# Moving the expert-weight split off GpSimd and rescheduling the gate-row broadcast and modulation work in the first two steps

A Trainium2 kernel in raw Bass, reviewed for correctness before it was run.

## The reference

~~~python
import numpy as np
import jax
import jax.numpy as jnp
def _softmax(x, axis=-1):
    return jax.nn.softmax(x, axis=axis)
def _gelu(x):
    return jax.nn.gelu(x, approximate=True)
def _silu(x):
    return jax.nn.silu(x)
def _sigmoid(x):
    return jax.nn.sigmoid(x)
def _layernorm(x, axis=-1, eps=1e-05):
    m = jnp.mean(x, axis=axis, keepdims=True)
    v = jnp.var(x, axis=axis, keepdims=True)
    return (x - m) / jnp.sqrt(v + eps)
def _scatter_add(tgt, idx, src, axis=0):
    return tgt.at[idx].add(src)
def _segment_sum(src, seg, n):
    return jax.ops.segment_sum(src, seg, n)
kernel_name = 'mk_adaln_d1_jaxref_r8_1dbc68'
def setup_inputs(seed: int=0):
    np.random.seed(seed)
    _w = jnp.asarray
    def _L0_attn_setup():
        import jax, jax.numpy as jnp
        import numpy as np
        D_MODEL = 128
        NUM_HEADS = 16
        HEAD_DIM = D_MODEL // NUM_HEADS
        WINDOW_SIZE = 64
        SCALE = float(np.sqrt(HEAD_DIM))
        key = jax.random.key(seed)
        k1, k2, k3 = jax.random.split(key, 3)
        B, S = (4, 256)
        x = jax.random.normal(k1, (B, S, D_MODEL), dtype=jnp.float32)
        W_qkv = jax.random.normal(k2, (3 * D_MODEL, D_MODEL), dtype=jnp.float32) * (1.0 / np.sqrt(D_MODEL))
        W_o = jax.random.normal(k3, (D_MODEL, D_MODEL), dtype=jnp.float32) * (1.0 / np.sqrt(D_MODEL))
        return {'x': x, 'W_qkv': W_qkv, 'W_o': W_o}
    _L0_attn_in = _L0_attn_setup()
    def _L0_ffn_setup():
        import jax, jax.numpy as jnp
        import numpy as np
        H = 128
        I = 64
        E = 8
        TOPK = 2
        NGROUP = 4
        TOPKG = 2
        SCALE = 1.0
        B, S = (4, 128)
        def _gate(xf, gate_weight, bias):
            T = xf.shape[0]
            logits = xf @ gate_weight.T
            scores = jax.nn.sigmoid(logits)
            scores_for_choice = scores + bias[None, :]
            gsz = E // NGROUP
            grp = scores_for_choice.reshape(T, NGROUP, gsz)
            group_scores = jax.lax.top_k(grp, 2)[0].sum(-1)
            _, group_idx = jax.lax.top_k(group_scores, TOPKG)
            rows = jnp.arange(T)[:, None]
            group_mask = jnp.zeros((T, NGROUP), xf.dtype).at[rows, group_idx].set(1.0)
            score_mask = jnp.broadcast_to(group_mask[:, :, None], (T, NGROUP, gsz)).reshape(T, E)
            tmp_scores = jnp.where(score_mask > 0, scores_for_choice, 0.0)
            _, topk_idx = jax.lax.top_k(tmp_scores, TOPK)
            topk_weight = jnp.take_along_axis(scores, topk_idx, axis=1)
            if TOPK > 1:
                topk_weight = topk_weight / (topk_weight.sum(-1, keepdims=True) + 1e-20)
            topk_weight = topk_weight * SCALE
            return (topk_idx, topk_weight)
        key = jax.random.key(seed)
        k0, k1, k2, k3, k4 = jax.random.split(key, 5)
        return {'hidden_states': jax.random.normal(k0, (B, S, H), jnp.float32), 'gate_weight': jax.random.normal(k1, (E, H), jnp.float32) * (1.0 / np.sqrt(H)), 'e_score_correction_bias': jnp.zeros((E,), jnp.float32), 'gate_proj': jax.random.normal(k2, (E, I, H), jnp.float32) * 0.02, 'up_proj': jax.random.normal(k3, (E, I, H), jnp.float32) * 0.02, 'down_proj': jax.random.normal(k4, (E, H, I), jnp.float32) * 0.02}
    _L0_ffn_in = _L0_ffn_setup()
    _L0_c = _w((lambda *s: np.random.randn(*s).astype(np.float32) * 0.05)(8, 128))
    _L0_wmod = _w((lambda *s: np.random.randn(*s).astype(np.float32) * 0.05)(128, 6 * 128) * 128 ** (-0.5))
    _d = {'L0_attn_x': _L0_attn_in['x'], 'L0_attn_W_qkv': _L0_attn_in['W_qkv'], 'L0_attn_W_o': _L0_attn_in['W_o'], 'L0_ffn_gate_weight': _L0_ffn_in['gate_weight'], 'L0_ffn_e_score_correction_bias': _L0_ffn_in['e_score_correction_bias'], 'L0_ffn_gate_proj': _L0_ffn_in['gate_proj'], 'L0_ffn_up_proj': _L0_ffn_in['up_proj'], 'L0_ffn_down_proj': _L0_ffn_in['down_proj'], 'L0_c': _L0_c, 'L0_wmod': _L0_wmod}
    _x0 = _d['L0_attn_x']
    _d['L0_attn_x'] = jax.random.normal(jax.random.fold_in(jax.random.key(seed), 1), (8, 256, 128), dtype=_x0.dtype)
    del _x0
    return _d
def reference(L0_attn_x, L0_attn_W_qkv, L0_attn_W_o, L0_ffn_gate_weight, L0_ffn_e_score_correction_bias, L0_ffn_gate_proj, L0_ffn_up_proj, L0_ffn_down_proj, L0_c, L0_wmod):
    def _L0_attn_ref(x, W_qkv, W_o):
        import jax, jax.numpy as jnp
        import numpy as np
        D_MODEL = 128
        NUM_HEADS = 16
        HEAD_DIM = D_MODEL // NUM_HEADS
        WINDOW_SIZE = 64
        SCALE = float(np.sqrt(HEAD_DIM))
        B, S, _ = x.shape
        qkv = jnp.einsum('bsd,ed->bse', x, W_qkv)
        qkv = qkv.reshape(B, S, 3, NUM_HEADS, HEAD_DIM)
        qkv = jnp.transpose(qkv, (2, 0, 3, 1, 4))
        Q, K, V = (qkv[0], qkv[1], qkv[2])
        idx = jnp.arange(S)
        half = WINDOW_SIZE // 2
        mask = jnp.abs(idx[:, None] - idx[None, :]) <= half
        scores = jnp.einsum('bhqd,bhkd->bhqk', Q, K) / SCALE
        scores = jnp.where(mask[None, None], scores, -jnp.inf)
        attn = jax.nn.softmax(scores, axis=-1)
        out = jnp.einsum('bhqk,bhkd->bhqd', attn, V)
        out = jnp.transpose(out, (0, 2, 1, 3)).reshape(B, S, D_MODEL)
        return jnp.einsum('bsd,ed->bse', out, W_o)
    def _L0_ffn_ref(hidden_states, gate_weight, e_score_correction_bias, gate_proj, up_proj, down_proj):
        import jax, jax.numpy as jnp
        import numpy as np
        H = 128
        I = 64
        E = 8
        TOPK = 2
        NGROUP = 4
        TOPKG = 2
        SCALE = 1.0
        B, S = (4, 128)
        def _gate(xf, gate_weight, bias):
            T = xf.shape[0]
            logits = xf @ gate_weight.T
            scores = jax.nn.sigmoid(logits)
            scores_for_choice = scores + bias[None, :]
            gsz = E // NGROUP
            grp = scores_for_choice.reshape(T, NGROUP, gsz)
            group_scores = jax.lax.top_k(grp, 2)[0].sum(-1)
            _, group_idx = jax.lax.top_k(group_scores, TOPKG)
            rows = jnp.arange(T)[:, None]
            group_mask = jnp.zeros((T, NGROUP), xf.dtype).at[rows, group_idx].set(1.0)
            score_mask = jnp.broadcast_to(group_mask[:, :, None], (T, NGROUP, gsz)).reshape(T, E)
            tmp_scores = jnp.where(score_mask > 0, scores_for_choice, 0.0)
            _, topk_idx = jax.lax.top_k(tmp_scores, TOPK)
            topk_weight = jnp.take_along_axis(scores, topk_idx, axis=1)
            if TOPK > 1:
                topk_weight = topk_weight / (topk_weight.sum(-1, keepdims=True) + 1e-20)
            topk_weight = topk_weight * SCALE
            return (topk_idx, topk_weight)
        Bv, Sv, Hv = hidden_states.shape
        xf = hidden_states.reshape(-1, Hv).astype(jnp.float32)
        topk_idx, topk_weight = _gate(xf, gate_weight.astype(jnp.float32), e_score_correction_bias.astype(jnp.float32))
        y = jnp.zeros_like(xf)
        for e in range(E):
            combine_w = jnp.where(topk_idx == e, topk_weight, 0.0).sum(-1)
            g = xf @ gate_proj[e].T
            u = xf @ up_proj[e].T
            o = jax.nn.silu(g) * u @ down_proj[e].T
            y = y + combine_w[:, None] * o
        return y.reshape(Bv, Sv, Hv)
    x = L0_attn_x
    mod = (_silu(L0_c) @ L0_wmod).reshape(L0_c.shape[0], 6, 1, -1)
    sa, ca, ga, sb, cb, gb = (mod[:, 0], mod[:, 1], mod[:, 2], mod[:, 3], mod[:, 4], mod[:, 5])
    ga = (2 * (ga >= 0) - 1) * jnp.maximum(jnp.abs(ga), 0.25)
    gb = (2 * (gb >= 0) - 1) * jnp.maximum(jnp.abs(gb), 0.25)
    h = _layernorm(x, axis=-1) * (1 + ca) + sa
    x = x + ga * _L0_attn_ref(h, L0_attn_W_qkv, L0_attn_W_o)
    h = _layernorm(x, axis=-1) * (1 + cb) + sb
    x = x + gb * _L0_ffn_ref(h, L0_ffn_gate_weight, L0_ffn_e_score_correction_bias, L0_ffn_gate_proj, L0_ffn_up_proj, L0_ffn_down_proj)
    return x
_drawn_inputs = setup_inputs
def setup_inputs(seed=0):
    import zlib
    import numpy as np
    out = dict(_drawn_inputs(seed))
    spreads = {'L0_ffn_e_score_correction_bias': (0.0, 0.8)}
    factors = {'L0_ffn_gate_weight': 8.0,
     'L0_ffn_gate_proj': 8.0,
     'L0_ffn_up_proj': 8.0,
     'L0_ffn_down_proj': 8.0}
    for name, (base, spread) in spreads.items():
        noise = np.random.default_rng([zlib.crc32(name.encode()), seed]).standard_normal(out[name].shape)
        drawn = base * np.exp(spread * noise) if base else spread * noise
        out[name] = jnp.asarray(drawn.astype(out[name].dtype))
    for name, factor in factors.items():
        out[name] = (out[name] * factor).astype(out[name].dtype)
    return out
~~~

## The kernel before

This version passed the check below.

Parts that the change does not touch are left out, as marked.

~~~python
from contextlib import ExitStack
import numpy as np
import concourse.bass as bass
from concourse import mybir
ALU = mybir.AluOpType
ACT = mybir.ActivationFunctionType
AX = mybir.AxisListType
F32 = mybir.dt.float32
F32R = mybir.dt.float32r
BF16 = mybir.dt.bfloat16
B, S, D = 8, 256, 128
H, DH = 16, 8
KB = 32
NKB = S // KB
G = D // KB
NHG = H // G
PAIR = 2
NPAIR = NHG // PAIR
QT = 2
QBT = NKB // QT
CELLS = 3 * QBT
LIVE = CELLS - 1
PARTS = QT * NPAIR
NSRC = 128 // KB
VW = G * DH + G
OP = 64
XBUF = 4
E, I = 8, 64
NT = S // 128
EI = E * I
NC_ = EI // 128
NG, GSZ = 4, 2
TOPK = TOPKG = 2
EPS = 1e-5
GATE_MIN = 0.25
MASKED = -1e30
BANK = 512
COMPARE_STEPS = 4 + 2 + 1 + 1
ROUTE = COMPARE_STEPS + 1 + 4
GPAD, EPAD = NG - 1, E - 1
MODS = 6
SA, CA, GA, SB, CB, GB = range(MODS)
C_ID = 0
C_MASK = C_ID + 128
C_NI = C_MASK + 2 * KB
C_ONES = C_NI + KB
C_REP = C_ONES + 128
C_DEN = C_REP + 128
C_HEAD = C_DEN + G
C_END = C_HEAD + G
# ... lines 51 to 64 left out
def live(t):
    return 1 if t == 0 else 0
def key_blocks(t):
    for kb in range(max(0, t * QBT - 1), min(NKB, (t + 1) * QBT + 1)):
# ... lines 69 to 72 left out
def view(ap, dims):
    return bass.AP(ap.tensor, ap.offset, [list(ap.ap[0])] + [list(d) for d in dims])
def program(nc, x, wqkv, wo, gate_w, bias, w_gu, w_down, c_t, wmod, consts, out):
    with ExitStack() as ctx:
        def sb(name, shape, dt=F32):
            return ctx.enter_context(nc.sbuf_tensor(name, shape, dt))
        def sem(name):
            return ctx.enter_context(nc.semaphore(name))
# ... lines 81 to 83 left out
        bias_sb = sb("bias_sb", [128, NT, E])
        wgu_sb = sb("wgu_sb", [128, 2, EI])
        wd_sb = sb("wd_sb", [128, NC_, D])
        ct_sb = sb("ct_sb", [128, B])
# ... lines 88 to 118 left out
        h2_hi, h2_lo = sb("h2_hi", [128, S], F32R), sb("h2_lo", [128, S], F32R)
        w_hi, w_lo = sb("w_hi", [128, 2, EI], F32R), sb("w_lo", [128, 2, EI], F32R)
        ex = sb("ex", [128, NT, E])
        exp1, score, choice = (sb(n, [128, NT, E]) for n in ("exp1", "score", "choice"))
# ... lines 123 to 133 left out
        ps = ctx.enter_context(nc.psum_tensor("ps", [128, 8, BANK], F32))
        OB, W0, W1, W2 = 4, 5, 6, 7
        c_loaded, mod1_loaded, mod_loaded, consts_loaded, qkv_loaded, w_loaded = (
            sem("c_loaded"), sem("mod1_loaded"), sem("mod_loaded"), sem("consts_loaded"), sem("qkv_loaded"),
            sem("w_loaded"))
        mod1_ready = sem("mod1_ready")
        zeroed, silu_step, mod_step, consts_made = sem("zeroed"), sem("silu_step"), sem("mod_step"), sem("consts_made")
        w_parts = sem("w_parts")
        dens_made, pads_made, earlier_beats = sem("dens_made"), sem("pads_made"), sem("earlier_beats")
        tanh_c_ready, mod_ps, gate_ps, gate_row_ready = (
            sem("tanh_c_ready"), sem("mod_ps"), sem("gate_ps"), sem("gate_row_ready"))
        x_loaded = [sem(f"x_loaded{k}") for k in range(XBUF)]
        out_stored, last_ready, last_actw_ready = sem("out_stored"), sem("last_ready"), sem("last_actw_ready")
# ... lines 147 to 175 left out
        def up_banks(b, t):
            return {(B - 2, 1): (0, 1), (B - 1, 0): (2, 3), (B - 1, 1): (0, 1)}.get((b, t), (W0, W1))
        def down_bank(b, t):
            return {B - 2: OB, B - 1: 2 + t}.get(b, W1)
        def value_block(source, g):
            dst = v_bd[g * KB:(g + 1) * KB, source:source + 1, 0:1, g * DH:g * DH + 1]
# ... lines 182 to 186 left out
        def _(sp):
# ... lines 188 to 190 left out
            def store(b, tiles):
                src = out_sb if b < B - 1 else out_last
                sp.dma_start(out[b].rearrange("(t p) d -> p t d", p=128)[:, tiles], src[:, tiles])\
                  .then_inc(out_stored, 16)
# ... lines 195 to 206 left out
            load_x(1)
            for dst, src in ((wo_sb, wo), (gw_sb, gate_w), (bias_sb, bias), (wgu_sb, w_gu), (wd_sb, w_down)):
                sp.dma_start(dst[:], src).then_inc(w_loaded, 16)
            steps(step)
            sp.wait_ge(out_ready, B - 1)
# ... lines 212 to 215 left out
            sp.wait_ge(out_stored, 16 * (B - 1 + NT))
        @block.gpsimd
        def _(pool):
            def norm_scale(b, var, mv, veps, step_done, rs, used, ready):
                wait(pool, var, b, NT, NT)
                nc.gpsimd.tensor_scalar(veps[:], mv[:, :, 1], EPS, None, ALU.add).then_inc(step_done, 1)
                wait(pool, step_done, b, 1, 1)
                wait(pool, used, b, NT, 0)
                nc.gpsimd.tensor_tensor(rs[:], veps[:], minus_half[:], ALU.pow).then_inc(ready, 1)
            def scale_x(b):
                norm_scale(b, ln1_var, mv1, veps1, eps1_step, rstd1, xn1_ready, rstd1_ready)
            def scale_wo(i):
                pool.wait_ge(gate_row_ready, min(i // 2 + 1, 4))
                wait(pool, wo_ps, i, 1, 0)
                nc.gpsimd.tensor_tensor(wo_g[:], wo_sb[:], gate_row[:, i, 0, :], ALU.mult).then_inc(wog_ready, 1)
            def weigh_experts(b, t):
                wait(pool, cw_ready, b, 1, 1)
                wait(pool, act_ready, b, NT, t + 1)
                wait(pool, actt_ps, b, NT, 0)
                nc.gpsimd.tensor_tensor(
                    act_w[:, t, :].rearrange("p (e i) -> p e i", e=E),
                    act[:, t, :].rearrange("p (e i) -> p e i", e=E),
# ... lines 238 to 240 left out
            def low_part(i):
                wait(pool, h2_hi_ready, i, 1, 1)
                wait(pool, up_ps, i, NT, 0)
                nc.gpsimd.tensor_tensor(h2_lo[:], h2_t[:], h2_hi[:].bitcast(F32), ALU.subtract)\
                  .then_inc(h2_lo_ready, 1)
            def add_output(b):
                wait(pool, yg_ready, b, 1, 1)
                wait(pool, out_stored, b, 16, 0)
                nc.gpsimd.tensor_tensor(out_sb[:], y_g[:], x1[:, b % 2], ALU.add).then_inc(out_ready, 1)
            def step(i, pre, tail, ffn):
                if tail:
                    scale_wo(i - 1)
                if ffn:
                    weigh_experts(i - 2, 0)
                if tail:
                    scale_x1(i - 1)
                if pre and i > 0:
                    scale_x(i + 1)
                if ffn:
                    weigh_experts(i - 2, 1)
                if tail:
                    low_part(i - 1)
                if ffn:
                    add_output(i - 2)
            nc.gpsimd.memset(minus_half[:], -0.5).then_inc(zeroed, 1)
            nc.gpsimd.memset(v_bd[:], 0.0).then_inc(zeroed, 1)
            nc.gpsimd.memset(o_t[:], 0.0).then_inc(zeroed, 1)
            pool.wait_ge(zeroed, 3)
            scale_x(0)
            scale_x(1)
            pool.wait_ge(w_loaded, 5 * 16)
            nc.gpsimd.tensor_copy(w_hi[:], wgu_sb[:]).then_inc(w_parts, 1)
            pool.wait_ge(w_parts, 1)
            nc.gpsimd.tensor_tensor(w_lo[:], wgu_sb[:], w_hi[:].bitcast(F32), ALU.subtract).then_inc(w_parts, 1)
            steps(step)
            scale_wo(B - 1)
            weigh_experts(B - 2, 0)
            scale_x1(B - 1)
            weigh_experts(B - 2, 1)
            low_part(B - 1)
            weigh_experts(B - 1, 0)
            add_output(B - 2)
        @block.scalar
        def _(act_e):
            def modulate_x(b):
                wait(act_e, xt_ps, b, 1, 1)
                wait(act_e, v_ps, b, 1, 0)
                nc.scalar.activation(h_t[:], ps[:, W0, 0:S], ACT.Identity, scale=mod[:, CA, b:b + 1],
                                     bias=mod[:, SA, b:b + 1]).then_inc(h_ready, 1)
            def keep_q(b):
                wait(act_e, q_ps, b, 1, 1)
                wait(act_e, scores_ps, b, QT * NHG, 0)
                nc.scalar.activation(q_sb[:], ps[:, W0, 0:S], ACT.Copy).then_inc(q_ready, 1)
            def keep_v(b):
                wait(act_e, v_ps, b, 1, 1)
                wait(act_e, pv_ps, b, PARTS, 0)
                for source in range(NSRC):
                    for g in range(G):
                        dst, src = value_block(source, g)
                        last = nc.scalar.activation(dst, src, ACT.Copy)
                last.then_inc(v_ready, 1)
            def modulate_h2(i):
                wait(act_e, h2t_ps, i, 1, 1)
                wait(act_e, up_ps, i, NT, 0)
                nc.scalar.activation(h2_t[:], ps[:, W2, 0:S], ACT.Identity, scale=mod[:, CB, i:i + 1],
                                     bias=mod[:, SB, i:i + 1]).then_inc(h2_ready, 1)
                wait(act_e, h2_ready, i, 1, 1)
                nc.scalar.activation(h2_hi[:], h2_t[:], ACT.Copy).then_inc(h2_hi_ready, 1)
            def route_input(i):
                wait(act_e, logits_ps, i, 1, 1)
                wait(act_e, route_step, i, ROUTE, 0)
                nc.scalar.activation(ex[:].rearrange("p t e -> p (t e)"), ps[:, W2, 0:NT * E], ACT.Exp,
                                     scale=-1.0).then_inc(ex_ready, 1)
            def keep_gates(part):
                wait(act_e, gate_ps, part, 1, 1)
                nc.scalar.activation(gate_row[:, 2 * part:2 * part + 2].rearrange("p b w d -> p (b w d)"),
                                     ps[:, W2 if part == 1 else W1, :], ACT.Copy).then_inc(gate_row_ready, 1)
            def keep_on(i):
                wait(act_e, ont_ps, i, 1, 1)
                nc.scalar.activation(on_t[:], ps[:, W2, 0:S], ACT.Copy).then_inc(ont_ready, 1)
            def exponentials(i, t, pair):
                part = t * NPAIR + pair + 1
                wait(act_e, shifted_ps, i, PARTS, part)
                wait(act_e, pv_ps, i - 1, PARTS, part)
                hgs, cols = slice(pair * PAIR, (pair + 1) * PAIR), slice(live(t) * KB, (live(t) + LIVE) * KB)
                nc.scalar.activation(probs[:, t, hgs, cols], ps[:, hgs, cols], ACT.Exp,
                                     scale=float(DH) ** -0.5).then_inc(probs_ready, 1)
            def keep_o(i):
                wait(act_e, pv_ps, i, PARTS, PARTS)
                wait(act_e, ot_ps, i, 1, 0)
                for p0 in (0, OP):
                    nc.scalar.activation(o_t[p0:p0 + VW].rearrange("p a q -> p (a q)"), ps[p0:p0 + VW, OB, :],
                                         ACT.Copy).then_inc(o_ready, 1)
            def tanh_gate(b, t):
                wait(act_e, up_ps, b, NT, t + 1)
                wait(act_e, gate_a_ready, b, NT, t)
                nc.scalar.activation(tanh_g[:], ps[:, up_banks(b, t)[0], :], ACT.Tanh, scale=0.5).then_inc(tanh_ready, 1)
            def keep_act_t(b, t):
                wait(act_e, actt_ps, b, NT, t + 1)
                nc.scalar.activation(act_t[:, t].rearrange("p c n -> p (c n)"), ps[:, W0 + t, :],
                                     ACT.Copy).then_inc(actt_ready, 1)
            def step(i, pre, tail, ffn):
                if tail:
                    keep_o(i - 1)
                if ffn:
                    tanh_gate(i - 2, 0)
                if tail:
                    keep_on(i - 1)
                if i < 2:
                    keep_gates(2 * i)
                exponentials(i, 0, 0)
                exponentials(i, 0, 1)
                if i < 2:
                    keep_gates(2 * i + 1)
                if i > 0:
                    keep_v(i)
                if ffn:
                    tanh_gate(i - 2, 1)
                if tail:
                    modulate_h2(i - 1)
                if i < 2:
                    modulate_x(i + 1)
                if ffn:
                    keep_act_t(i - 2, 0)
                if ffn:
                    keep_act_t(i - 2, 1)
                if tail:
                    route_input(i - 1)
                exponentials(i, 1, 0)
                if pre and i >= 2:
                    modulate_x(i + 1)
                exponentials(i, 1, 1)
                if pre:
                    keep_q(i + 1)
            act_e.dma_start(ct_sb[:], c_t).then_inc(c_loaded, 16)
            nc.scalar.preload_act_table(ACT.Exp)
            act_e.wait_ge(c_loaded, 16)
            nc.scalar.activation(ct_t[:], ct_sb[:], ACT.Tanh, scale=0.5).then_inc(tanh_c_ready, 1)
            act_e.wait_ge(mod1_ready, 2)
            modulate_x(0)
            act_e.wait_ge(zeroed, 3)
            keep_q(0)
            keep_v(0)
            steps(step)
            keep_o(B - 1)
            tanh_gate(B - 2, 0)
            keep_on(B - 1)
            tanh_gate(B - 2, 1)
            keep_act_t(B - 2, 0)
            modulate_h2(B - 1)
            route_input(B - 1)
            keep_act_t(B - 2, 1)
            tanh_gate(B - 1, 0)
            tanh_gate(B - 1, 1)
            keep_act_t(B - 1, 0)
            keep_act_t(B - 1, 1)
        @block.tensor
        def _(pe):
            def transpose_norm(b, bank, xn, ready, done):
                wait(pe, ready, b, NT, NT)
                for t in range(NT):
                    last = nc.tensor.transpose(ps[:, bank, t * 128:(t + 1) * 128], xn[:, t, :], ident)
                last.then_inc(done, 1)
            def transpose_x(b):
                wait(pe, actt_ready, b - 3, NT, 1)
                transpose_norm(b, W0, xn1, xn1_ready, xt_ps)
            def project_qk(b):
                wait(pe, h_ready, b, 1, 1)
                if b == 1:
                    pe.wait_ge(gate_row_ready, 2)
                wait(pe, ex_ready, b - 2, 1, 1)
                nc.tensor.matmul(ps[:, W2, 0:S], wqkv_sb[:, 1], h_t[:], start=True, stop=True).then_inc(k_ps, 1)
                nc.tensor.matmul(ps[:, W0, 0:S], wqkv_sb[:, 0], h_t[:], start=True, stop=True).then_inc(q_ps, 1)
            def project_v(b):
                wait(pe, h_ready, b, 1, 1)
                wait(pe, o_ready, b - 1, 2, 2)
                for t in range(NT):
                    last = nc.tensor.matmul(ps[:, OB, t * D:(t + 1) * D], h_t[:, t * 128:(t + 1) * 128],
                                            wqkv_sb[:, 2], start=True, stop=True)
                last.then_inc(v_ps, 1)
            def scores(i, t):
                if t == 0:
                    wait(pe, k_ready, i, 1, 1)
                    wait(pe, q_ready, i, 1, 1)
                wait(pe, probs_ready, i, PARTS, t * NPAIR)
                for n, (kb, lo, hi) in enumerate(key_blocks(t)):
                    for hg in range(NHG):
                        rows = slice(hg * KB, (hg + 1) * KB)
                        at = cell(t, kb, hi) * KB
                        nc.tensor.matmul(
                            view(ps[:, hg, at:at + 1], [[(QBT - 1) * KB, hi - lo + 1], [1, KB]]),
                            k_bd[rows, kb].rearrange("p g k -> p (g k)"),
                            view(q_sb[rows, hi * KB:hi * KB + 1], [[-KB, hi - lo + 1], [1, KB]]),
                            start=(n == 0), stop=False, skip_group_check=True)
                for hg in range(NHG):
                    rows = slice(hg * KB, (hg + 1) * KB)
                    nc.tensor.matmul(
                        view(ps[:, hg, 0:1], [[2 * QBT * KB, 2], [KB, QBT], [1, KB]]), rep_bf[rows],
                        view(mask_bf[rows, 0, 0:1], [[KB, 2], [0, QBT], [1, KB]]),
                        start=False, stop=False, skip_group_check=True).then_inc(scores_ps, 1)
            def subtract_max(i, t, pair):
                wait(pe, shift_ready, i, PARTS, t * NPAIR + pair + 1)
                for hg in range(pair * PAIR, (pair + 1) * PAIR):
                    last = nc.tensor.matmul(ps[:, hg, 0:CELLS * KB], quad_ones[:],
                                            view(shift[:, hg, 0:1], [[0, 3], [1, QBT * KB]]),
                                            start=False, stop=True, skip_group_check=True)
                last.then_inc(shifted_ps, 1)
            def weigh_values(i, t, pair):
                wait(pe, probs_ready, i, PARTS, t * NPAIR + pair + 1)
                if t == 0 and pair == 0:
                    wait(pe, v_ready, i, 1, 1)
                for n, (kb, lo, hi) in enumerate(key_blocks(t)):
                    for g in range(PAIR):
                        hg = pair * PAIR + g
                        p0, c0 = OP * g, S * pair
                        at = cell(t, kb, lo) * KB
                        last = nc.tensor.matmul(ps[p0:p0 + VW, OB, c0 + lo * KB:c0 + (hi + 1) * KB], v_bd[:, kb, hg, :],
                                                view(probs[:, t, hg, at:at + 1], [[-(QBT - 1) * KB, hi - lo + 1], [1, KB]]),
                                                start=(t == 0 and pair == 0 and n == 0),
                                                stop=(t == QT - 1 and kb == NKB - 1), skip_group_check=True)
                last.then_inc(pv_ps, 1)
            def logits(b):
                if b == 0:
                    pe.wait_ge(w_loaded, 5 * 16)
                wait(pe, h2_ready, b, 1, 1)
                for t in range(NT):
                    last = nc.tensor.matmul(ps[:, W2, t * E:(t + 1) * E], h2_t[:, t * 128:(t + 1) * 128],
                                            gw_sb[:], start=True, stop=True)
                last.then_inc(logits_ps, 1)
            def up(b, t):
                if t == 0:
                    if b + 2 < B:
                        wait(pe, q_ready, b + 2, 1, 1)
                    if b == 0:
                        pe.wait_ge(w_parts, 2)
                        pe.wait_ge(gate_row_ready, 4)
                    wait(pe, h2_hi_ready, b, 1, 1)
                    wait(pe, h2_lo_ready, b, 1, 1)
                    if b < B - 1:
                        wait(pe, yg_ready, b - 1, 1, 1)
                    else:
                        wait(pe, probs_ready, b, PARTS, PARTS)
                elif b < B - 2:
                    wait(pe, act_ready, b, NT, t)
                elif b == B - 2:
                    wait(pe, probs_ready, B - 1, PARTS, PARTS - 1)
                else:
                    wait(pe, act_ready, B - 2, NT, NT)
                tok = slice(t * 128, (t + 1) * 128)
                for w in range(2):
                    bank = up_banks(b, t)[w]
                    nc.tensor.matmul(ps[:, bank, :], h2_hi[:, tok], w_hi[:, w], start=True, stop=False)
                    nc.tensor.matmul(ps[:, bank, :], h2_hi[:, tok], w_lo[:, w], start=False, stop=False)
                    last = nc.tensor.matmul(ps[:, bank, :], h2_lo[:, tok], w_hi[:, w], start=False, stop=True)
                last.then_inc(up_ps, 1)
            def transpose_act(b, t):
                if b == B - 1 and t == 1:
                    pe.wait_ge(last_actw_ready, 1)
                else:
                    wait(pe, actw_ready, b, NT, t + 1)
                if b < B - 1:
                    wait(pe, act_ready, b, NT, NT if b < B - 2 else 1)
                else:
                    wait(pe, actt_ready, b - 1, NT, NT)
                for c in range(NC_):
                    last = nc.tensor.transpose(ps[:, W0 + t, c * 128:(c + 1) * 128],
                                               act_w[:, t, c * 128:(c + 1) * 128], ident)
                last.then_inc(actt_ps, 1)
            def down(b, t):
                wait(pe, actt_ready, b, NT, NT if b < B - 2 else t + 1)
                for c in range(NC_):
                    last = nc.tensor.matmul(ps[:, down_bank(b, t), t * D:(t + 1) * D], act_t[:, t, c, :],
                                            wd_sb[:, c, :], start=(c == 0), stop=(c == NC_ - 1))
                last.then_inc(down_ps, 1)
            def transpose_o(i):
                wait(pe, o_ready, i, 2, 2)
# ... lines 517 to 519 left out
                for t in range(NT):
                    for pair in range(2):
                        at = (t * 2 + pair) * 128
                        last = nc.tensor.transpose(ps[:, W2, at:at + OP + VW], o_t[:, pair, t * 128:(t + 1) * 128],
                                                   con[0:OP + VW, C_ID:C_ID + OP + VW])
                last.then_inc(ot_ps, 1)
            def transpose_on(i):
                wait(pe, on_ready, i, 1, 1)
                for t in range(NT):
                    last = nc.tensor.transpose(ps[:, W2, t * 128:(t + 1) * 128], o_n[:, t, :], ident)
                last.then_inc(ont_ps, 1)
            def output_projection(i):
                wait(pe, ont_ready, i, 1, 1)
                wait(pe, wog_ready, i, 1, 1)
                for t in range(NT):
                    last = nc.tensor.matmul(ps[:, W2, t * D:(t + 1) * D], on_t[:, t * 128:(t + 1) * 128],
                                            wo_g[:], start=True, stop=True)
                last.then_inc(wo_ps, 1)
            def transpose_x1(i):
                wait(pe, x1_ready, i, 1, 1)
                transpose_norm(i, W2, xn2, xn2_ready, h2t_ps)
            def modulation(js, bank):
                for j in js:
                    last = nc.tensor.matmul(ps[:, bank, j * B:(j + 1) * B], wm_sb[:, j * D:(j + 1) * D], silu_c[:],
                                            start=True, stop=True)
                last.then_inc(mod_ps, 1)
            def gates_part(part):
                if part == 0:
                    pe.wait_ge(mod_step, 6)
                if part >= 2:
                    pe.wait_ge(gate_row_ready, 1 if part == 2 else 3)
                for n in range(4):
                    last = nc.tensor.matmul(ps[:, W2 if part == 1 else W1, n * D:(n + 1) * D],
                                            view(gates[:, n % 2, 2 * part + n // 2:2 * part + n // 2 + 1], [[0, 128]]),
                                            ident, start=True, stop=True)
                last.then_inc(gate_ps, 1)
            def step(i, pre, tail, ffn):
                scores(i, 0)
                if i == 0:
                    pe.wait_ge(mod_loaded, 16)
                    modulation((GA, SB, CB, GB), W2)
                if tail:
                    transpose_o(i - 1)
                if i > 0:
                    project_v(i)
                if ffn:
                    up(i - 2, 0)
                if tail:
                    transpose_on(i - 1)
                if i < 2:
                    gates_part(2 * i)
                subtract_max(i, 0, 0)
                subtract_max(i, 0, 1)
                if i < 2:
                    gates_part(2 * i + 1)
                if tail:
                    output_projection(i - 1)
                if ffn:
                    up(i - 2, 1)
                scores(i, 1)
                weigh_values(i, 0, 0)
                weigh_values(i, 0, 1)
                if tail:
                    transpose_x1(i - 1)
                if i < 2:
                    transpose_x(i + 1)
                if ffn:
                    transpose_act(i - 2, 0)
                if ffn:
                    transpose_act(i - 2, 1)
                if tail:
                    logits(i - 1)
                subtract_max(i, 1, 0)
                subtract_max(i, 1, 1)
                if pre and i >= 2:
                    transpose_x(i + 1)
                if ffn:
                    down(i - 2, 0)
                if ffn:
                    down(i - 2, 1)
                if pre:
                    project_qk(i + 1)
                weigh_values(i, 1, 0)
                weigh_values(i, 1, 1)
            pe.wait_ge(silu_step, 2)
            pe.wait_ge(mod1_loaded, 16)
            modulation((SA, CA), W1)
            pe.wait_ge(consts_loaded, 16)
            transpose_x(0)
            pe.wait_ge(qkv_loaded, 16)
            project_qk(0)
            project_v(0)
            pe.wait_ge(consts_made, 4)
            pe.wait_ge(dens_made, 1)
            steps(step)
# ... lines 615 to 632 left out
        def _(dve):
# ... lines 634 to 639 left out
            def normalise(b, xs, mv, rs, rs_ready, xn, ready):
                wait(dve, rs_ready, b, 1, 1)
                for t in range(NT):
                    nc.vector.tensor_scalar(xn[:, t, :], xs[:, t, :], mv[:, t, 0:1], rs[:, t:t + 1],
                                            ALU.subtract, ALU.mult).then_inc(ready, 1)
            def norm1(b):
                wait(dve, x_loaded[b % XBUF], b // XBUF, 16, 16)
                norm_stats(b, x_sb[:, b % XBUF], stats1, ln1_stat, mv1, ln1_var)
            def norm1_apply(b):
                wait(dve, xt_ps, b, 1, 0)
                normalise(b, x_sb[:, b % XBUF], mv1, rstd1, rstd1_ready, xn1, xn1_ready)
            def keep_k(b):
                wait(dve, k_ps, b, 1, 1)
                wait(dve, scores_ps, b, QT * NHG, 0)
                nc.vector.tensor_tensor(k_bd[:], view(ps[:, W2, 0:1], [[KB, NKB], [0, G], [1, KB]]),
                                        view(con[:, C_HEAD:C_HEAD + 1], [[0, NKB], [1, G], [0, KB]]),
                                        ALU.mult).then_inc(k_ready, 1)
# ... lines 657 to 734 left out
            def normalise_o(i):
                wait(dve, ot_ps, i, 1, 1)
                nc.vector.reciprocal(
                    rden[:].rearrange("p t (a g) -> p (t a) g", g=G),
                    view(ps[:, W2, G * DH:G * DH + 1], [[OP, NT * NHG], [1, G]])).then_inc(rden_ready, 1)
                wait(dve, rden_ready, i, 1, 1)
                nc.vector.tensor_tensor(
                    o_n[:].rearrange("p t (a g d) -> p (t a) g d", a=NHG, g=G),
                    view(ps[:, W2, 0:1], [[OP, NT * NHG], [DH, G], [1, DH]]),
                    view(rden[:, 0, 0:1], [[G, NT * NHG], [1, G], [0, DH]]), ALU.mult).then_inc(on_ready, 1)
            def residual(i):
                wait(dve, wo_ps, i, 1, 1)
                wait(dve, out_ready, i - 2, 1, 1)
                nc.vector.tensor_tensor(x1[:, i % 2], ps[:, W2, 0:NT * D].rearrange("p (t d) -> p t d", t=NT),
                                        x_sb[:, i % XBUF], ALU.add).then_inc(x1_ready, 1)
            def norm2(i):
                wait(dve, x1_ready, i, 1, 1)
                norm_stats(i, x1[:, i % 2], stats2, ln2_stat, mv2, ln2_var)
            def gate_output(b):
                wait(dve, down_ps, b, NT, NT)
                wait(dve, out_ready, b, 1, 0)
                nc.vector.tensor_tensor(
                    y_g[:], ps[:, down_bank(b, 0), 0:NT * D].rearrange("p (t d) -> p t d", t=NT),
                    view(gate_row[:, b, 1, :], [[0, NT], [1, D]]), ALU.mult).then_inc(yg_ready, 1)
            def finish_output(t):
                b = B - 1
                wait(dve, down_ps, b, NT, t + 1)
                nc.vector.tensor_tensor(y_last[:, t], ps[:, down_bank(b, t), t * D:(t + 1) * D],
                                        gate_row[:, b, 1, :], ALU.mult).then_inc(yg_ready, 1)
                dve.wait_ge(yg_ready, B + t)
                nc.vector.tensor_tensor(out_last[:, t], y_last[:, t], x1[:, b % 2, t], ALU.add)\
                  .then_inc(last_ready, 1)
            def apply_norm2(i):
                wait(dve, h2t_ps, i, 1, 0)
                normalise(i, x1[:, i % 2], mv2, rstd2, rstd2_ready, xn2, xn2_ready)
            def finish_modulation():
                dve.wait_ge(mod_ps, 2)
                nc.vector.tensor_copy(mod[:, GA:].rearrange("p m b -> p (m b)"), ps[:, W2, GA * B:MODS * B])\
                  .then_inc(mod_step, 1)
                dve.wait_ge(mod_step, 1)
                nc.vector.tensor_scalar(mod[:, CB, :], mod[:, CB, :], 1.0, None, ALU.add).then_inc(mod_step, 1)
                nc.vector.tensor_scalar(gsign[:], mod[:, GA::3, :], 0.0, 2.0, ALU.is_ge, ALU.mult).then_inc(mod_step, 1)
                nc.vector.scalar_tensor_tensor(out=gabs[:], in0=mod[:, GA::3, :], scalar=-1.0, in1=mod[:, GA::3, :],
                                               op0=ALU.mult, op1=ALU.max).then_inc(mod_step, 1)
                dve.wait_ge(mod_step, 4)
                nc.vector.tensor_scalar(gsize[:], gabs[:], GATE_MIN, None, ALU.max).then_inc(mod_step, 1)
                dve.wait_ge(mod_step, 5)
                nc.vector.scalar_tensor_tensor(out=gates[:], in0=gsign[:], scalar=-1.0, in1=gsize[:],
                                               op0=ALU.add, op1=ALU.mult).then_inc(mod_step, 1)
            def step(i, pre, tail, ffn):
                block_max(i, 0)
                if i == 0:
                    finish_modulation()
                if tail:
                    normalise_o(i - 1)
                row_maximum(i, 0)
                if ffn:
                    activate(i - 2, 0)
                if tail:
                    residual(i - 1)
                    norm2(i - 1)
                if pre and i > 0:
                    norm1(i + 1)
                block_max(i, 1)
                if tail:
                    apply_norm2(i - 1)
                if ffn:
                    activate(i - 2, 1)
                if pre and i > 0:
                    norm1_apply(i + 1)
                row_maximum(i, 1)
                if tail:
                    route_compare(i - 1)
                if pre:
                    keep_k(i + 1)
                if ffn:
                    gate_output(i - 2)
                if tail:
                    route_weights(i - 1)
            dve.memset(blkmax[:], -3e38).then_inc(consts_made, 1)
            dve.memset(gsum[:], -3e38).then_inc(pads_made, 1)
            dve.memset(allowed[:], -3e38).then_inc(pads_made, 1)
            norm1(0)
            dve.wait_ge(tanh_c_ready, 1)
            nc.vector.scalar_tensor_tensor(out=silu2_c[:], in0=ct_t[:], scalar=1.0, in1=ct_sb[:],
                                           op0=ALU.add, op1=ALU.mult).then_inc(silu_step, 1)
            dve.wait_ge(silu_step, 1)
            nc.vector.tensor_scalar(silu_c[:], silu2_c[:], 0.5, None, ALU.mult).then_inc(silu_step, 1)
            norm1_apply(0)
            dve.wait_ge(mod_ps, 1)
            nc.vector.tensor_copy(mod[:, SA, :], ps[:, W1, SA * B:(SA + 1) * B]).then_inc(mod1_ready, 1)
            nc.vector.tensor_scalar(mod[:, CA, :], ps[:, W1, CA * B:(CA + 1) * B], 1.0, None, ALU.add)\
              .then_inc(mod1_ready, 1)
            dve.wait_ge(consts_loaded, 16)
            nc.vector.tensor_copy(rep_bf[:], con[:, C_REP:C_REP + 128]).then_inc(consts_made, 1)
            nc.vector.tensor_copy(mask_bf[:].rearrange("p a q -> p (a q)"),
                                  con[:, C_MASK:C_MASK + 2 * KB]).then_inc(consts_made, 1)
            nc.vector.tensor_copy(quad_ones[:], con[:, C_ONES:C_ONES + 128]).then_inc(consts_made, 1)
            dve.wait_ge(zeroed, 3)
            nc.vector.tensor_copy(view(v_bd[:, 0, 0, G * DH:G * DH + 1], [[VW, NKB * NHG], [1, G]]),
                                  view(con[:, C_DEN:C_DEN + 1], [[0, NKB * NHG], [1, G]])).then_inc(dens_made, 1)
            keep_k(0)
            norm1(1)
            norm1_apply(1)
            steps(step)
            normalise_o(B - 1)
            activate(B - 2, 0)
            residual(B - 1)
            norm2(B - 1)
            activate(B - 2, 1)
            apply_norm2(B - 1)
            route_compare(B - 1)
            activate(B - 1, 0)
            route_weights(B - 1)
            activate(B - 1, 1)
            wait(dve, act_ready, B - 1, NT, NT)
            wait(dve, cw_ready, B - 1, 1, 1)
            nc.vector.tensor_tensor(
                act_w[:, 1, :].rearrange("p (e i) -> p e i", e=E), act[:, 1, :].rearrange("p (e i) -> p e i", e=E),
                view(cw[:, 1, :], [[1, E], [0, I]]), ALU.mult).then_inc(last_actw_ready, 1)
            gate_output(B - 2)
            for t in range(NT):
                finish_output(t)
def launch_inputs(a):
# ... lines 859 to 872 left out
def kernel(**inputs):
# ... lines 874 to 877 left out
    aps = {k: nc.dram_tensor(k, v.shape, F32, kind="ExternalInput").ap() for k, v in arrays.items()}
    out = nc.dram_tensor("out", (B, S, D), F32, kind="ExternalOutput").ap()
# ... lines 880 to 882 left out
~~~

## The change

The change shortens the start of the pipeline. The high part of the gate/up weights is now made on ScalarE in step 0 and the low part on VectorE, so GpSimd enters its step loop without a large copy and subtract. The four gate-row broadcasts all go through bank W1 and are placed after the x transpose and after the second softmax shift, off the path to the first exponentials. `finish_modulation` and `norm1_apply(1)` move behind `row_maximum(0, 0)` so that the first softmax is not held up by them.

~~~diff
--- before.py
+++ after.py
@@ -267,12 +267,8 @@
             nc.gpsimd.memset(o_t[:], 0.0).then_inc(zeroed, 1)
             pool.wait_ge(zeroed, 3)
             scale_x(0)
             scale_x(1)
-            pool.wait_ge(w_loaded, 5 * 16)
-            nc.gpsimd.tensor_copy(w_hi[:], wgu_sb[:]).then_inc(w_parts, 1)
-            pool.wait_ge(w_parts, 1)
-            nc.gpsimd.tensor_tensor(w_lo[:], wgu_sb[:], w_hi[:].bitcast(F32), ALU.subtract).then_inc(w_parts, 1)
             steps(step)
             scale_wo(B - 1)
             weigh_experts(B - 2, 0)
             scale_x1(B - 1)
@@ -313,9 +309,13 @@
                                      scale=-1.0).then_inc(ex_ready, 1)
             def keep_gates(part):
                 wait(act_e, gate_ps, part, 1, 1)
                 nc.scalar.activation(gate_row[:, 2 * part:2 * part + 2].rearrange("p b w d -> p (b w d)"),
-                                     ps[:, W2 if part == 1 else W1, :], ACT.Copy).then_inc(gate_row_ready, 1)
+                                     ps[:, W1, :], ACT.Copy).then_inc(gate_row_ready, 1)
+            def split_weights():
+                act_e.wait_ge(w_loaded, 5 * 16)
+                nc.scalar.activation(w_hi[:].rearrange("p w e -> p (w e)"), wgu_sb[:].rearrange("p w e -> p (w e)"),
+                                     ACT.Copy).then_inc(w_parts, 1)
             def keep_on(i):
                 wait(act_e, ont_ps, i, 1, 1)
                 nc.scalar.activation(on_t[:], ps[:, W2, 0:S], ACT.Copy).then_inc(ont_ready, 1)
             def exponentials(i, t, pair):
@@ -345,22 +345,21 @@
                 if ffn:
                     tanh_gate(i - 2, 0)
                 if tail:
                     keep_on(i - 1)
-                if i < 2:
-                    keep_gates(2 * i)
                 exponentials(i, 0, 0)
                 exponentials(i, 0, 1)
-                if i < 2:
-                    keep_gates(2 * i + 1)
                 if i > 0:
                     keep_v(i)
                 if ffn:
                     tanh_gate(i - 2, 1)
                 if tail:
                     modulate_h2(i - 1)
                 if i < 2:
                     modulate_x(i + 1)
+                    keep_gates(2 * i)
+                if i == 0:
+                    split_weights()
                 if ffn:
                     keep_act_t(i - 2, 0)
                 if ffn:
                     keep_act_t(i - 2, 1)
@@ -369,8 +368,10 @@
                 exponentials(i, 1, 0)
                 if pre and i >= 2:
                     modulate_x(i + 1)
                 exponentials(i, 1, 1)
+                if i < 2:
+                    keep_gates(2 * i + 1)
                 if pre:
                     keep_q(i + 1)
             act_e.dma_start(ct_sb[:], c_t).then_inc(c_loaded, 16)
             nc.scalar.preload_act_table(ACT.Exp)
@@ -405,10 +406,8 @@
                 wait(pe, actt_ready, b - 3, NT, 1)
                 transpose_norm(b, W0, xn1, xn1_ready, xt_ps)
             def project_qk(b):
                 wait(pe, h_ready, b, 1, 1)
-                if b == 1:
-                    pe.wait_ge(gate_row_ready, 2)
                 wait(pe, ex_ready, b - 2, 1, 1)
                 nc.tensor.matmul(ps[:, W2, 0:S], wqkv_sb[:, 1], h_t[:], start=True, stop=True).then_inc(k_ps, 1)
                 nc.tensor.matmul(ps[:, W0, 0:S], wqkv_sb[:, 0], h_t[:], start=True, stop=True).then_inc(q_ps, 1)
             def project_v(b):
@@ -545,12 +544,12 @@
                 last.then_inc(mod_ps, 1)
             def gates_part(part):
                 if part == 0:
                     pe.wait_ge(mod_step, 6)
-                if part >= 2:
-                    pe.wait_ge(gate_row_ready, 1 if part == 2 else 3)
+                if part > 0:
+                    pe.wait_ge(gate_row_ready, part)
                 for n in range(4):
-                    last = nc.tensor.matmul(ps[:, W2 if part == 1 else W1, n * D:(n + 1) * D],
+                    last = nc.tensor.matmul(ps[:, W1, n * D:(n + 1) * D],
                                             view(gates[:, n % 2, 2 * part + n // 2:2 * part + n // 2 + 1], [[0, 128]]),
                                             ident, start=True, stop=True)
                 last.then_inc(gate_ps, 1)
             def step(i, pre, tail, ffn):
@@ -565,14 +564,10 @@
                 if ffn:
                     up(i - 2, 0)
                 if tail:
                     transpose_on(i - 1)
-                if i < 2:
-                    gates_part(2 * i)
                 subtract_max(i, 0, 0)
                 subtract_max(i, 0, 1)
-                if i < 2:
-                    gates_part(2 * i + 1)
                 if tail:
                     output_projection(i - 1)
                 if ffn:
                     up(i - 2, 1)
@@ -582,16 +577,19 @@
                 if tail:
                     transpose_x1(i - 1)
                 if i < 2:
                     transpose_x(i + 1)
+                    gates_part(2 * i)
                 if ffn:
                     transpose_act(i - 2, 0)
                 if ffn:
                     transpose_act(i - 2, 1)
                 if tail:
                     logits(i - 1)
                 subtract_max(i, 1, 0)
                 subtract_max(i, 1, 1)
+                if i < 2:
+                    gates_part(2 * i + 1)
                 if pre and i >= 2:
                     transpose_x(i + 1)
                 if ffn:
                     down(i - 2, 0)
@@ -766,8 +764,11 @@
                   .then_inc(last_ready, 1)
             def apply_norm2(i):
                 wait(dve, h2t_ps, i, 1, 0)
                 normalise(i, x1[:, i % 2], mv2, rstd2, rstd2_ready, xn2, xn2_ready)
+            def split_low():
+                dve.wait_ge(w_parts, 1)
+                nc.vector.tensor_tensor(w_lo[:], wgu_sb[:], w_hi[:].bitcast(F32), ALU.subtract).then_inc(w_parts, 1)
             def finish_modulation():
                 dve.wait_ge(mod_ps, 2)
                 nc.vector.tensor_copy(mod[:, GA:].rearrange("p m b -> p (m b)"), ps[:, W2, GA * B:MODS * B])\
                   .then_inc(mod_step, 1)
@@ -782,13 +783,14 @@
                 nc.vector.scalar_tensor_tensor(out=gates[:], in0=gsign[:], scalar=-1.0, in1=gsize[:],
                                                op0=ALU.add, op1=ALU.mult).then_inc(mod_step, 1)
             def step(i, pre, tail, ffn):
                 block_max(i, 0)
+                if tail:
+                    normalise_o(i - 1)
+                row_maximum(i, 0)
                 if i == 0:
                     finish_modulation()
-                if tail:
-                    normalise_o(i - 1)
-                row_maximum(i, 0)
+                    norm1_apply(1)
                 if ffn:
                     activate(i - 2, 0)
                 if tail:
                     residual(i - 1)
@@ -806,8 +808,10 @@
                 if tail:
                     route_compare(i - 1)
                 if pre:
                     keep_k(i + 1)
+                if i == 0:
+                    split_low()
                 if ffn:
                     gate_output(i - 2)
                 if tail:
                     route_weights(i - 1)
@@ -834,9 +838,8 @@
             nc.vector.tensor_copy(view(v_bd[:, 0, 0, G * DH:G * DH + 1], [[VW, NKB * NHG], [1, G]]),
                                   view(con[:, C_DEN:C_DEN + 1], [[0, NKB * NHG], [1, G]])).then_inc(dens_made, 1)
             keep_k(0)
             norm1(1)
-            norm1_apply(1)
             steps(step)
             normalise_o(B - 1)
             activate(B - 2, 0)
             residual(B - 1)
~~~

## The check

The check is the build for the chip, then a run in the instruction-level simulator with its race detector on. The run must end, and the outputs must be finite and agree with the reference within bounds. The ways it can end:

A. it passes
B. a data race: two accesses to the same memory (SBUF, PSUM or DRAM) that nothing orders, a PSUM bank conflict among them
C. a semaphore race: a wait that different increments can meet, or an increment or clear that is not ordered with a wait and can change what the wait sees
D. deadlock or hang: instructions wait on each other for ever, whether the build finds the cycle, the simulator stops, or the run times out
E. NaN or inf turns up in an output or on the way
F. wrong values: finite, but they differ from the reference by more than the check allows
G. a read of memory that was never written or still holds another tile's data, or an access out of bounds
H. the build refuses the kernel: no space, an operand or instruction that the hardware rules do not allow, or a check of the builder such as low-precision accumulation
I. the chip stops the program with an error

## The review, before the run

The risk is in waits that were removed or moved, so each is followed to every reader it protected.

**W1.**
- `modulation((SA, CA), W1)` is read by VectorE into `mod1_ready`. ScalarE waits for 2 of that before `modulate_x(0)`, and PE has seen the resulting `h_ready` before `gates_part(0)`.
- Parts 1 to 3 each run `pe.wait_ge(gate_row_ready, part)`, so every earlier evacuation is over.
- `up(0, 0)` still waits for 4, and `keep_gates(3)` runs in step 1. Safe.

**W2.** `project_qk(1)` lost its `gate_row_ready` wait, but W2 no longer holds gate rows. It holds the GA..GB modulation, whose copy raises `mod_step` to 1. PE has passed `mod_step >= 6` in `gates_part(0)`, earlier in step 0. Safe.

**W0.** `transpose_x(1)` follows `q_ready >= 1`, and `project_qk(1)` follows `h_ready >= 2`. Safe.

**Deadlock, step 0.**
- `finish_modulation` needs `mod_ps` 2, which PE posts before `subtract_max(0, 0, 0)`.
- `transpose_x(1)` needs `xn1_ready` 4 from the moved `norm1_apply(1)`. That needs only `xt_ps` 1 and `rstd1_ready` 2.
- `gates_part(1)` needs `keep_gates(0)`, which ScalarE reaches after `modulate_x(1)`.
- `keep_gates(1)` needs `gate_ps` 2, posted before `project_qk(1)`. No cycle.

**Deadlock, step 1.** `gates_part(2)` needs count 2 from step 0, and `gates_part(3)` needs `keep_gates(2)`, which precedes `route_input(0)`. No cycle.

**`mv1`, `rstd1`, `xn1`.** `norm1(2)` is in step 1, after the moved apply. GpSimd's `scale_x(2)` waits for `xn1_ready` 4. Safe.

**`w_parts`.** ScalarE raises it to 1, VectorE waits for 1 and raises it to 2, and PE waits for 2. The increments are ordered. `wgu_sb` is covered on ScalarE by its own `w_loaded` wait and on VectorE through `w_parts`.

**Dtypes.** ScalarE already writes `h2_hi` as F32R with `Copy`, so `w_hi` made the same way raises nothing new. `w_lo` has matching `[128, 2, 512]` operands.

**`w_loaded` on GpSimd: the place that deserves the least trust.** The deleted `pool.wait_ge(w_loaded, 5 * 16)` stood before `steps(step)`. It protected more than `wgu_sb`: the same five DMAs load `wo_sb`, and GpSimd reads it in `scale_wo`:

`nc.gpsimd.tensor_tensor(wo_g[:], wo_sb[:], gate_row[:, i, 0, :], ALU.mult)`

For i = 0 the waits are `gate_row_ready >= 1` and `wait(pool, wo_ps, 0, 1, 0)`, whose threshold is zero. GpSimd's earlier waits are `zeroed` and the layernorm semaphores.

Could `gate_row_ready >= 1` carry the DMA's completion?
- The increment comes from `keep_gates(0)`, which in ScalarE's step 0 stands before `split_weights()`, so ScalarE has not yet waited for `w_loaded`.
- Backwards the chain is `gate_ps` 1, PE's `gates_part(0)`, `mod_step` 6, `mod_ps` 2 and `mod_loaded`. PE's only `w_loaded` wait is in `logits(0)`, in step 1 after `output_projection(0)`.
- The VectorE code shown has no `w_loaded` wait.

So nothing orders the `wo` DMA write of `wo_sb` before the read in `scale_wo(0)`. Issue order on SP does not help: the Trainium skill's "DMA: Bandwidth & Descriptors" says only the full completion count shows that data has landed.

Later trips are covered. `low_part(0)` waits for `h2_hi_ready` 1, which ScalarE posts in step 1 after `split_weights`.

In time the small `wo` load, first of the five, very likely lands long before step 1. The values would then be right and no NaN would appear. The race detector should still report the unordered DMA write and GpSimd read. A `w_loaded` wait on GpSimd before `scale_wo(0)` would close it.

Chances: A 9%, B 82%, C 1%, D 2%, E 1%, F 1%, G 3%, H 1%, I 0%.

Forecast: B

## The result

The version failed with a data race.

~~~text
RaceCondition: Single-core race (core 0)
READ(wo_sb) without proper synchronization with prior op WRITE(wo_sb) that updates w_loaded to 16, but this READ only waited on w_loaded >= 0. The prior op is SDMA packets on HWDGE queue of SP (qSPDynamicHW) engines 0,1,2,3,4,5,6,7,8,9,10,11,12,13,14,15 (#6 on engine 0).
Prior Instruction I-58 :  SP DMACopy out=[dt.float32@wo_sb_set:[[128, 128], [1, 128]]] in=[dt.float32@wo_set:[[128, 128], [1, 128]]] queue=qSPDynamicHW mode=Copy oob_is_err=True cce_op=AluOpType.bypass single_packet=False ant_dge_precooked=True  update:S[w_loaded]+=16
Current Instruction I-108 :  PL TensorTensor wait:S[gate_row_ready]>=1 out=[dt.float32@wo_g_set:[[128, 128], [1, 128]]] in=[dt.float32@wo_sb_set:[[128, 128], [1, 128]], dt.float32@gate_row_set:[[2048, 128], [1, 128]]] op=AluOpType.mult  update:S[wog_ready]++1
~~~

## The repair

A later version passed the same check. Against the failing version:

~~~diff
--- before.py
+++ after.py
@@ -219,18 +219,20 @@
             def norm_scale(b, var, mv, veps, step_done, rs, used, ready):
                 wait(pool, var, b, NT, NT)
                 nc.gpsimd.tensor_scalar(veps[:], mv[:, :, 1], EPS, None, ALU.add).then_inc(step_done, 1)
                 wait(pool, step_done, b, 1, 1)
                 wait(pool, used, b, NT, 0)
                 nc.gpsimd.tensor_tensor(rs[:], veps[:], minus_half[:], ALU.pow).then_inc(ready, 1)
             def scale_x(b):
                 norm_scale(b, ln1_var, mv1, veps1, eps1_step, rstd1, xn1_ready, rstd1_ready)
             def scale_wo(i):
+                if i == 0:
+                    pool.wait_ge(w_loaded, 5 * 16)
                 pool.wait_ge(gate_row_ready, min(i // 2 + 1, 4))
                 wait(pool, wo_ps, i, 1, 0)
                 nc.gpsimd.tensor_tensor(wo_g[:], wo_sb[:], gate_row[:, i, 0, :], ALU.mult).then_inc(wog_ready, 1)
             def weigh_experts(b, t):
                 wait(pool, cw_ready, b, 1, 1)
                 wait(pool, act_ready, b, NT, t + 1)
                 wait(pool, actt_ps, b, NT, 0)
                 nc.gpsimd.tensor_tensor(
                     act_w[:, t, :].rearrange("p (e i) -> p e i", e=E),
~~~

## Why

**The fault.** The change deletes four lines from GpSimd's opening, among them `pool.wait_ge(w_loaded, 5 * 16)`. That wait fed the weight split, which moved to other engines. It was also the only wait ordering GpSimd's first read of `wo_sb` after the load.

SP starts five DMAs on one semaphore in the loop `for dst, src in ((wo_sb, wo), (gw_sb, gate_w), ...)`. Each one adds 16 to `w_loaded`, and the first fills `wo_sb`. That is the prior instruction in the message, the SP DMACopy into `wo_sb_set` that "updates w_loaded to 16".

The reader is in `scale_wo`:

`nc.gpsimd.tensor_tensor(wo_g[:], wo_sb[:], gate_row[:, i, 0, :], ALU.mult)`

GpSimd's `step` calls it first under `if tail:` as `scale_wo(i - 1)`, so the first call is `scale_wo(0)`. Its explicit waits are `gate_row_ready` at `min(0 // 2 + 1, 4)` = 1 and `wait(pool, wo_ps, i, 1, 0)`, which asks for nothing at i = 0. The message shows the same: the one wait printed on the PL TensorTensor is `S[gate_row_ready]>=1`.

**Why that wait does not carry the load.** The first `gate_row_ready` increment is `keep_gates(0)`. In ScalarE's step 0 it stands before `split_weights()`, the place of ScalarE's new `w_loaded` wait.

Going further back, `gates_part(0)` on PE depends on `mod_step`, then on `mod_ps` and `mod_loaded`. PE's own `w_loaded` wait is in `logits(0)`, which follows `output_projection(0)`, and that in turn needs the result of `scale_wo(0)`. No path from the DMA's completion reaches the read, which is what "only waited on w_loaded >= 0" states.

**The repair.** It adds two lines to `scale_wo`:

`if i == 0:`
`    pool.wait_ge(w_loaded, 5 * 16)`

The wait now stands in GpSimd's stream before the first read of `wo_sb`, and by program order before all later ones. The value 80 is the right one, because five DMAs share the semaphore. The Trainium skill's "DMA: Bandwidth & Descriptors" says that a partial count does not tell which bytes have landed, and that later DMAs can fill the count of an earlier one.

This is a cure: the read cannot start before the data is there. The rest of the diff is context. The moved gate rows, the single W1 bank, the moved `norm1_apply(1)` and the split on ScalarE and VectorE all remain, and the version passed, so none of them had to change.

Another ordering may exist. `keep_gates(1)` follows `split_weights()` on ScalarE, so asking for `gate_row_ready >= 2` in `scale_wo(0)` would appear to carry the load too (not run).

**Not settled.** The runs do not show whether the DMA had landed in simulated time when the read took place, so they do not show whether the output would have been wrong.

## On a chip

It could do harm: nothing holds `scale_wo(0)` back until `wo_sb` has landed, so a late load would give batch 0 a wrong `wo_g` with no error raised. That rests on the code and on the DMA skill page's rule that only the full completion count means the data has landed. How likely the load is to be that late is not shown.

## The review in hindsight

The review named the fault and chose the right letter. The deciding step was to ask what else the deleted wait covered: "It protected more than `wgu_sb`: the same five DMAs load `wo_sb`, and GpSimd reads it in `scale_wo`".

It then tested whether the remaining wait could carry the ordering. It noted that `keep_gates(0)` "in ScalarE's step 0 stands before `split_weights()`", and that PE's only `w_loaded` wait comes after `output_projection(0)`. The message shows exactly that pair, the `wo_sb` DMA against a TensorTensor waiting on `gate_row_ready` at 1. The fix it proposed is the one the repair made.

One statement remains an estimate: that the load "very likely lands long before step 1". No run shown measures that.

## What to carry to other kernels

When work moves from one engine to another and its wait goes with it, list every later read on the old engine that the wait also covered, above all when one semaphore serves several loads. For each such read, follow the waits that are left back to the DMA's completion. A wait on another engine's semaphore helps if that engine had itself waited for the load, directly or through a chain of other waits, before the increment in question. Where several DMAs that may be in flight together share a semaphore, wait for the full sum before the first use.
